# A change to a kernel

A Trainium2 kernel in raw Bass. Each change is traced through the code before it is run; then its result is given, and at the end why.

## The inputs

From the reference program:

~~~python
kernel_name = 'mk_decoder_postln_d1_seqx_r2_098e56'
~~~

The reference program's inputs, by name, type and shape:

~~~text
x: float32 [4, 1024, 512]
ctx_1024: float32 [4, 1024, 512]
mask_BxSxS2_ik1: int32 [4, 1024, 1024]
L0_attn_Wa: float32 [512, 16]
L0_attn_ba: float32 [16]
L0_attn_We: float32 [512, 16]
L0_attn_be: float32 [16]
L0_attn_Wi: float32 [512, 512]
L0_attn_Wo: float32 [512, 512]
L0_attn_Wv: float32 [512, 512]
L0_attn_Wout: float32 [512, 512]
L0_attn_chi: float32 [16]
L0_attn_beta_p: float32 [16]
L0_attn_iv_p: float32 [16]
L0_attn_ov_p: float32 [16]
L0_xattn_Wq: float32 [512, 512]
L0_xattn_bq: float32 [512]
L0_xattn_Wk: float32 [512, 512]
L0_xattn_bk: float32 [512]
L0_xattn_Wv: float32 [512, 512]
L0_xattn_bv: float32 [512]
L0_xattn_Wo: float32 [512, 512]
L0_xattn_bo: float32 [512]
L0_ffn_sim_matrix: float32 [512, 16]
L0_ffn_gates: float32 [16]
L0_ffn_q_proj: float32 [16, 512, 64]
L0_ffn_k_proj: float32 [16, 512, 64]
L0_ffn_v_proj: float32 [16, 512, 64]
L0_ffn_o_proj: float32 [16, 64, 512]
~~~

## The kernel

This version passes the check below. Parts that the changes do not touch are left out, as marked.

~~~python
import math
from contextlib import ExitStack
import concourse.bass as bass
from concourse import mybir
P = 128
B, S, D, H = 4, 1024, 512, 16
DH = D // H
KT = D // P
TT = S // P
CH = 512
NC_ = S // CH
HALF = TT // NC_
PAIRS = H // 2
VW = DH + 2
EPS = 1e-5
SCALE = DH ** -0.5
MASKED = -57344.0 * 16384.0
ABSENT = -1e8
STACK_DMAS = 6
SLOTS = 3
PRING = 4
ALU = mybir.AluOpType
ACT = mybir.ActivationFunctionType
AX = mybir.AxisListType
# ... lines 25 to 29 left out
def attention_steps(masked):
    smax = lambda p: [("smax", p, h, t, c) for h in range(2) for t in range(TT) for c in range(NC_)]
    steps = [("Q", g, c) for g in range(KT) for c in range(NC_)]
# ... lines 33 to 40 left out
    for n, step in enumerate(rest):
# ... lines 42 to 49 left out
    GAPS = 4
# ... lines 51 to 93 left out
def attention(nc, masked, io):
    steps = attention_steps(masked)
    uses = [s for s in steps if s[0] not in ("st", "pv")]
    PER = len(uses) // 2
# ... lines 98 to 100 left out
    with ctx:
# ... lines 102 to 104 left out
        ctx.enter_context(nc.sbuf_tensor(f"arena{int(masked)}", [P, size], mybir.dt.uint8))
        start = -(-base // 64) * 64
        wide = {F32: 4, F32R: 4, BF16: 2, FP8: 1, I32: 4}
        def sb(name, shape, dt=F32, at=None):
            n = wide[dt]
            for k in shape[1:]:
                n *= k
            if at is None:
                at = start + used[0]
                used[0] += -(-n // 64) * 64
                assert used[0] + 64 <= size, (name, used[0], size)
            t = nc.alloc_sbuf_tensor_at(f"{name}_{int(masked)}", shape, dt, offset=at)
            place[name] = at
            return t
        place = {}
        sem = lambda n: ctx.enter_context(nc.semaphore(f"{n}_{int(masked)}"))
# ... lines 121 to 134 left out
        eye = sb("eye", [P, P])
# ... lines 136 to 155 left out
            ones = sb("ones", [P, 1])
# ... lines 157 to 172 left out
        psum = lambda n, shape: ctx.enter_context(nc.psum_tensor(f"{n}_{int(masked)}", shape, F32))
# ... lines 174 to 180 left out
        work_full = [sem(f"work_full{b}") for b in range(2)]
        work_free = [sem(f"work_free{b}") for b in range(2)]
        stage_full = [sem(f"stage_full{b}") for b in range(2)]
        stage_free = sem("stage_free")
# ... lines 185 to 229 left out
        NCH = len(chunks)
        upto = lambda what: max(n for n, c in enumerate(chunks) if c[0] == what) + 1
        def chunk_parts(what, k):
            if what in ("x", "x2"):
                return x_hi[:, k, :], x_lo[:, k, :]
            w = w1 if what in ("wq", "wv") else w0
            half = lambda part: w[:, part, 2 * k:2 * k + 2, :].rearrange("p k n -> p (k n)")
            return half(0), half(1)
        def wait_full(eng, i, step):
            n = use_no[step]
            eng.wait_ge(work_full[n % 2], i * PER + n // 2 + 1)
            return work[n % 2], work_free[n % 2]
        def alone(eng):
            eng.sem_inc(apart, 1)
        def chunks_of(what):
            return [n for n in range(NCH) if chunks[n][0] == what]
        SHARED = len([c for c in chunks if c[0] in shared])
        def nth_in_slot(n):
            return len([m for m in range(n + 1) if m % 2 == n % 2])
        def wait_place(eng, i, what):
            if what == "wq":
                eng.wait_ge(pv_done, 1 + i * PAIRS * TT)
            else:
                eng.wait_ge(proj_done, 1 + i * 4 + 1)
            eng.wait_ge(chunk_ready, i * NCH + chunks_of(what)[0])
# ... lines 255 to 317 left out
                def max_row(p):
                    sp.wait_ge(mrow_ready, i * PAIRS + p + 1)
                    alone(sp)
                    sp.dma_start(stack[3 * DH:3 * DH + 1, p % SLOTS, 0:2, :].bitcast(F32),
                                 mrow[:, :].bitcast(F32)).then_inc(mrow_in[p % SLOTS], 16)
# ... lines 323 to 343 left out
            def split(raw, hi, lo):
                pool.tensor_scalar(hi, raw, 1.0, 0.0, ALU.mult, ALU.add)
                pool.drain()
                return pool.tensor_tensor(lo, raw, hi.bitcast(F32), ALU.subtract)
# ... lines 348 to 435 left out
        def _(pe):
            pe.wait_ge(setup, 3)
            pe.wait_ge(const_in, 16 * (7 if masked else 27))
            with pe.Fori(0, B) as i:
                def parts(out, hi_l, lo_l, hi_r, lo_r):
                    for k in range(KT):
                        for n, (a, b) in enumerate(((hi_l, hi_r), (hi_l, lo_r), (lo_l, hi_r))):
                            last = pe.matmul(out, a(k), b(k), start=(k == 0 and n == 0),
                                             stop=(k == KT - 1 and n == 2))
                    return last
                def smax_ready(p):
                    s = p % SLOTS
                    pe.wait_ge(stacked[s], (i * len(pair_slots[s]) + pair_slots[s].index(p) + 1) * STACK_DMAS * 16)
                for step in steps:
# ... lines 450 to 493 left out
                    if kind in ("Q", "K"):
                        _, g, c = step
                        w = w1 if kind == "Q" else w0
                        if g == 0 and c == 0:
                            pe.wait_ge(chunk_ready, i * NCH + (upto("wq") if kind == "Q" else
                                                               before_group0))
                        last = parts(bank[:, :], lambda k: w[:, 0, k, g * P:(g + 1) * P],
# ... lines 501 to 503 left out
                    elif kind == "V":
                        t = step[1]
                        if t == 0:
                            pe.wait_ge(chunk_ready, i * NCH + upto("wv"))
                        last = parts(bank[:, :], lambda k: x_hi[:, k, t * P:(t + 1) * P],
                                     lambda k: x_lo[:, k, t * P:(t + 1) * P],
# ... lines 510 to 555 left out
                    elif kind == "RZ":
                        pe.wait_ge(vm_ready, i + 1)
                        pe.wait_ge(chunk_ready, i * NCH + upto("wo"))
                        last = parts(bank[:, :], lambda k: vm[:, 0, k, :], lambda k: vm[:, 1, k, :],
                                     lambda k: w0[:, 0, k, :], lambda k: w0[:, 1, k, :])
                    elif kind == "out":
                        t = step[1]
                        if t == 0:
                            pe.wait_ge(chunk_ready, i * NCH + upto("wo"))
                        pe.wait_ge(ct_split, 1 + i * TT + t + 1)
                        last = parts(bank[:, :], lambda k: qk[:, t % 4, k * P:(k + 1) * P],
# ... lines 567 to 574 left out
                    elif kind == "pad":
                        last = pe.matmul(bank[0:2 * TT, 0:P], mm[:, :], neg_eye[:, :], start=True, stop=True)
                    last.then_inc(work_full[n % 2], 1)
                    if step in (("Q", KT - 1, NC_ - 1), ("K", KT - 1, NC_ - 1), ("V", TT - 1), ("out", TT - 1)):
                        pe.drain().then_inc(proj_done, 1)
# ... lines 580 to 582 left out
        def _(act):
# ... lines 584 to 593 left out
            with act.Fori(0, B) as i:
                def split_hi(what):
                    wait_place(act, i, what)
                    alone(act)
                    for n in chunks_of(what):
                        act.wait_ge(stage_full[n % 2], (i * (NCH // 2) + nth_in_slot(n)) * 16)
                        act.activation(chunk_parts(*chunks[n])[0], stage[:, n % 2, :], ACT.Copy).then_inc(hi_split, 1)
                def load_mask_pieces(src, pieces):
                    for n in pieces:
                        t, c = n // NC_ % TT, n % NC_
                        act.wait_ge(mstage_free, 1 + i * 2 * NC_ * TT + max(n - 1, 0))
                        alone(act)
                        act.dma_start(mstage[:, n % 2, :],
                                      src[bass.ds(i, 1), t * P:(t + 1) * P, c * CH:(c + 1) * CH]
                                      .rearrange("b p s -> (b p) s")).then_inc(mstage_full[n % 2], 16)
                for step in steps:
# ... lines 610 to 614 left out
                    if kind in ("Q", "K"):
# ... lines 616 to 629 left out
                        else:
                            act.activation(dst, bank[:, :], ACT.Copy).then_inc(free, 1)
                    elif kind == "EX":
                        c = step[1]
# ... lines 634 to 636 left out
                    elif kind == "mneg":
                        bank, free = wait_full(act, i, step)
                        p = step[1]
                        if p > 0:
                            s = (p - 1) % SLOTS
                            act.wait_ge(mrow_in[s], (i * len(pair_slots[s]) + pair_slots[s].index(p - 1) + 1) * 16)
                        act.activation(mrow[:, :], bank[0:2 * TT, 0:P], ACT.Copy).then_inc(free, 1)
                        act.drain().then_inc(mrow_ready, 1)
                    elif kind == "apx":
                        bank, free = wait_full(act, i, step)
                        _, p, c = step
                        act.wait_ge(u_ready, 1 + (i * PAIRS + p) * NC_)
                        act.activation(apx[:, c, :], bank[:, :], ACT.Copy).then_inc(free, 1)
                        act.drain().then_inc(apx_ready, 1)
                    elif kind == "RZ":
                        bank, free = wait_full(act, i, step)
                        act.activation(rz[:, :], bank[:, :], ACT.Copy).then_inc(free, 1)
                        act.drain().then_inc(rz_ready, 1)
                    elif kind == "pad":
# ... lines 656 to 666 left out
                    elif kind == "xt":
                        t = step[1]
                        if t == 0:
                            for c in range(NC_):
                                half = slice(c * HALF, (c + 1) * HALF)
                                act.wait_ge(var_ready, i * NC_ + c + 1)
                                act.activation(sd[:, half], tmp[:, half], ACT.Sqrt).then_inc(sd_ready, 1)
                        if t == TT - 1:
                            act.wait_ge(x_ready, i * TT + TT)
# ... lines 676 to 679 left out
                        act.activation(xts[:, :, t * P:(t + 1) * P], bank[:, :].rearrange("p (k n) -> p k n", k=KT),
                                       ACT.Copy).then_inc(free, 1)
                        if t % HALF == HALF - 1:
                            c = t // HALF
# ... lines 684 to 691 left out
        def _(dve):
# ... lines 693 to 729 left out
            with dve.Fori(0, B) as i:
                def take_sums(p):
                    alone(dve)
                    dve.drain()
                    dve.wait_ge(pv_done, 1 + i * PAIRS * TT + (p + 1) * TT)
                    for c in range(NC_):
                        if masked:
                            dve.tensor_copy(u[:, c, :], acc[:, c, :]).then_inc(u_ready, 1)
                        else:
                            dve.wait_ge(apx_ready, (i * PAIRS + p) * NC_ + c + 1)
                            dve.tensor_tensor(u[:, c, :], acc[:, c, :], apx[:, c, :], ALU.mult).then_inc(u_ready, 1)
                def split_lo(what):
                    wait_place(dve, i, what)
                    alone(dve)
                    for j, n in enumerate(chunks_of(what)):
                        hi, lo = chunk_parts(*chunks[n])
                        dve.wait_ge(hi_split, i * SHARED + (len(chunks_of("wq")) if what == "x2" else 0) + j + 1)
                        alone(dve)
                        dve.tensor_tensor(lo, stage[:, n % 2, :], hi.bitcast(F32), ALU.subtract)\
                           .then_inc(stage_free, 1)
                        dve.drain().then_inc(chunk_ready, 1)
                def maxima(p):
                    if p > 0:
                        n = use_no[("mneg", p - 1)]
                        dve.wait_ge(work_full[n % 2], i * PER + n // 2 + 1)
                    alone(dve)
                    dve.drain()
# ... lines 757 to 766 left out
                for step in steps:
# ... lines 768 to 786 left out
                    if kind == "V":
# ... lines 788 to 790 left out
                        if masked:
                            dve.tensor_tensor(v_ext[:, t, :, 0:DH], val,
                                              bv[:, :].rearrange("p (h d) -> p h d", h=H), ALU.add).then_inc(free, 1)
                        else:
                            dve.tensor_tensor(v_ext[:, t, :, 0:DH], val,
                                              gate[:, t, :].unsqueeze(2).to_broadcast([P, H, DH]),
                                              ALU.mult).then_inc(free, 1)
                    elif kind == "EX":
                        bank, free = wait_full(dve, i, step)
                        c = step[1]
                        z = gate_t[0:2 * H, c * CH:(c + 1) * CH]
                        dve.tensor_scalar(z, bank[0:2 * H, :], bsm[:, 0:1], -87.0, ALU.add, ALU.max).then_inc(free, 1)
                        dve.drain().then_inc(gate_sum, 1)
                        dve.wait_ge(gate_exp, i * NC_ + c + 1)
# ... lines 805 to 815 left out
                    elif kind == "smax":
# ... lines 817 to 824 left out
                        else:
                            dve.tensor_reduce(mx[:, p % 2, j:j + 1], bank[:, :], AX.X, ALU.max).then_inc(free, 1)
                        if (h, t, c) == (1, TT - 1, NC_ - 1):
                            maxima(p)
# ... lines 829 to 862 left out
                    elif kind == "out":
                        t = step[1]
                        bank, free = wait_full(dve, i, step)
                        if t == 0:
                            dve.wait_ge(res_in, i * 16 + 16)
                        dve.tensor_tensor(y[:, t, :], bank[:, :], y[:, t, :], ALU.add).then_inc(free, 1)
                        dve.drain()
                        dve.bn_stats(stats[:, :], y[:, t, :])
# ... lines 871 to 873 left out
                        if t == HALF or t == TT - 1:
                            half = slice(c * HALF, (c + 1) * HALF)
                            dve.drain()
                            dve.tensor_scalar(tmp[:, half], mv[:, half, 1], EPS, None, ALU.add).then_inc(var_ready, 1)
                        if t in (HALF + 1, TT - 1):
                            dve.wait_ge(sd_ready, i * NC_ + c + 1)
# ... lines 880 to 887 left out
                            dve.tensor_scalar(sd[:, half], sd[:, half], -0.5, 1.5, ALU.mult, ALU.add)
                            dve.drain()
                            dve.tensor_tensor(rstd[:, half], rstd[:, half], sd[:, half], ALU.mult)
                            dve.drain()
                        if t > HALF:
                            ready = range((t - HALF - 1) * 2, (t - HALF) * 2) if t < TT - 1 else range(HALF, TT)
                            for q in ready:
                                dve.tensor_scalar(y[:, q, :], y[:, q, :], mv[:, q, 0:1], rstd[:, q:q + 1],
                                                  ALU.subtract, ALU.mult).then_inc(x_ready, 1)
E = 16
HD = 64
WIDE = E * HD
FK = WIDE // P
RING = 8
INV = HD ** -0.5
def ffn_steps():
    steps = [("SQ",), ("LT", 0), ("LT", 1), ("LG",)] + [("proj", w, t) for w in range(6) for t in range(TT)]
    steps += [("turn", n) for n in range(TT // 2)]
    halves = lambda qt: range(1 if qt < TT // 2 else 2)
    for n in range(TT + 2):
        if 2 <= n:
            steps += [("mixed_t", n - 2, g) for g in range(2)]
        if n < TT:
            steps += [("score", n, c) for c in halves(n)]
        if 1 <= n <= TT:
            steps += [("prob_t", n - 1, c) for c in halves(n - 1)]
        if 2 <= n:
            steps.append(("out", n - 2))
        if 1 <= n <= TT:
            steps.append(("pv", n - 1))
    while len(steps) % RING:
        steps.append(("pad", len(steps) % RING))
    return steps
def expert_layer(nc, io):
    steps = ffn_steps()
    PER = len(steps) // RING
    use_no = {s: n for n, s in enumerate(steps)}
    ctx = ExitStack()
    with ctx:
# ... lines 927 to 929 left out
        ctx.enter_context(nc.sbuf_tensor("arena_e", [P, size], mybir.dt.uint8))
        def sb(name, shape, dt=F32, at=None):
            n = 4
            for k in shape[1:]:
                n *= k
            if at is None:
                at = start + used[0]
                used[0] += -(-n // 64) * 64
                assert used[0] + 64 <= size, (name, used[0], size)
            place[name] = at
            return nc.alloc_sbuf_tensor_at(f"{name}_e", shape, dt, offset=at)
        place = {}
        sem = lambda n: ctx.enter_context(nc.semaphore(f"{n}_e"))
        w_in = sb("w_in", [P, 6, 2, KT, CH], F32R)
        w_out = sb("w_out", [P, 2, FK, D], F32R)
        x = sb("x", [P, 2, KT, S], F32R)
        prob = sb("prob", [P, 2, S], at=place["x"])
        mixed_t = sb("mixed_t", [P, 2, FK, P], F32R, at=place["x"] + 8 * S)
        prob_t = sb("prob_t", [P, TT, P])
        y = sb("y", [P, TT, D])
        w_stage = sb("w_stage", [P, 2, KT, CH], at=place["y"])
        weighted = sb("weighted", [P, 2, CH])
        mixed = sb("mixed", [P, E, HD], at=place["weighted"])
        lg_t = sb("lg_t", [E, S], at=place["weighted"])
        part = sb("part", [P, HD])
        qkv = sb("qkv", [P, 3, TT, HD])
        q_t = sb("q_t", [HD, S])
        k_t = sb("k_t", [HD, S])
        eye = sb("eye", [P, P])
        causal = sb("causal", [P, P])
        lower = sb("lower", [P, E, E])
        squares = sb("squares", [P, 2, S], at=place["q_t"])
        sim_raw = sb("sim_raw", [P, KT, E])
        sim_sq = sb("sim_sq", [P, KT, E])
        sim = sb("sim", [P, 2, KT, E], F32R)
        ones = sb("ones", [P, P])
        norm = sb("norm", [P, 4, E])
        gates = sb("gates", [P, E])
        lg = sb("lg", [P, TT, E])
        rw = sb("rw", [P, TT, E])
        pick = sb("pick", [P, TT, E])
        beats = sb("beats", [P, TT, E, E], at=place["q_t"])
        small = sb("small", [P, 10, TT])
        nmax = sb("nmax", [P, TT, 2])
# ... lines 974 to 979 left out
        rstd = sb("rstd", [P, TT])
        tmp = sb("tmp", [P, TT])
        bank_of = [ctx.enter_context(nc.psum_tensor(f"work{b}_e", [P, CH], F32)) for b in range(RING)]
        const_in = sem("const_in")
        setup = sem("setup")
        apart = sem("apart")
        norm_sem = sem("norm_sem")
        work_full = [sem(f"work_full{b}") for b in range(RING)]
        work_free = [sem(f"work_free{b}") for b in range(RING)]
        stage_full = [sem(f"stage_full{b}") for b in range(2)]
        stage_free = sem("stage_free")
        w_hi = sem("w_hi")
        w_ready = sem("w_ready")
        x_over = sem("x_over")
        x_raw = sem("x_raw")
        x_hi = sem("x_hi")
        squared = sem("squared")
        squares_used = sem("squares_used")
        scores_done = sem("scores_done")
        sums_in = sem("sums_in")
        lt_ready = sem("lt_ready")
        x_ready = sem("x_ready")
        proj_done = sem("proj_done")
        res_in = sem("res_in")
        roots = sem("roots")
        lg_ready = sem("lg_ready")
        exp_ready = sem("exp_ready")
        qkv_ready = sem("qkv_ready")
        turned_in = sem("turned_in")
        masked_in = sem("masked_in")
        prob_ready = sem("prob_ready")
        prob_t_ready = sem("prob_t_ready")
        mixed_ready = sem("mixed_ready")
        hi_ready = sem("hi_ready")
        lo_ready = sem("lo_ready")
        var_ready = sem("var_ready")
        sd_ready = sem("sd_ready")
        y_ready = sem("y_ready")
        stored = sem("stored")
        w_chunks = [w_in[:, w, :, :, :] for w in range(6)]
        w_chunks += [w_out[:, :, n * KT:(n + 1) * KT, :] for n in range(FK // KT)]
        NW = len(w_chunks)
        halves = lambda qt: range(1 if qt < TT // 2 else 2)
        keys = lambda qt, c: min(CH, (qt + 1) * P - c * CH)
        scored = lambda qt: sum(len(halves(q)) for q in range(qt + 1))
        SC = scored(TT - 1)
        def wait_full(eng, i, step):
            n = use_no[step]
            eng.wait_ge(work_full[n % RING], i * PER + n // RING + 1)
            return bank_of[n % RING], work_free[n % RING]
        def alone(eng):
            eng.sem_inc(apart, 1)
        block = ctx.enter_context(nc.Block("experts"))
        @block.sync
        def _(sp):
            for t, src in ((eye, io["eye"]), (causal, io["causal"])):
                sp.dma_start(t[:, :], src).then_inc(const_in, 16)
            sp.dma_start(lower[:, :, :], io["lower"].partition_broadcast(P)).then_inc(const_in, 16)
            sp.dma_start(gates[:, :], io["gates"].partition_broadcast(P)).then_inc(const_in, 16)
            sp.dma_start(sim_raw[:, :, :], io["sim"].rearrange("(k p) e -> p k e", p=P)).then_inc(const_in, 16)
            def load_x(i):
                sp.dma_start(x[:, 1, :, :].bitcast(F32), io["src_t"][bass.ds(i, 1), :, :]
                             .rearrange("b (k p) s -> p (b k) s", p=P)).then_inc(x_raw, 16)
            def load_res(i):
                sp.dma_start(y[:, :, :], io["res"][bass.ds(i, 1), :, :].rearrange("b (t p) d -> p (b t) d", p=P))\
                  .then_inc(res_in, 16)
            def store(i):
                sp.dma_start(io["out"][bass.ds(i, 1), :, :].rearrange("b (t p) d -> p (b t) d", p=P), y[:, :, :])\
                  .then_inc(stored, 16)
            for n in range(NW):
                if n == 1:
                    load_x(0)
                if n >= 2:
                    sp.wait_ge(stage_free, n - 1)
                if n < 6:
                    src = io[("wq", "wk", "wv")[n // 2]][:, (n % 2) * CH:(n % 2 + 1) * CH]
                else:
                    src = io["wo"][(n - 6) * D:(n - 5) * D, :]
                sp.dma_start(w_stage[:, n % 2, :, :], src.rearrange("(k p) n -> p k n", p=P))\
                  .then_inc(stage_full[n % 2], 16)
            sp.wait_ge(stage_free, NW)
            load_res(0)
            sp.wait_ge(setup, 3)
            with sp.Fori(0, B - 1) as i:
                sp.wait_ge(proj_done, i + 1)
                alone(sp)
                load_x(i + 1)
                sp.wait_ge(y_ready, i * TT + TT)
                alone(sp)
                store(i)
                sp.wait_ge(stored, 1 + (i + 1) * 16)
                alone(sp)
                load_res(i + 1)
            sp.wait_ge(y_ready, B * TT)
            store(B - 1)
            sp.wait_ge(stored, 1 + B * 16)
        @block.gpsimd
        def _(pool):
            for count in (*work_free, x_over, squares_used, scores_done, stored):
                pool.sem_inc(count, 1)
            pool.drain().then_inc(setup, 1)
            pool.wait_ge(setup, 3)
            with pool.Fori(0, B) as i:
                pool.wait_ge(scores_done, 1 + i)
                pool.wait_ge(x_raw, i * 16 + 16)
                alone(pool)
                for k in range(KT):
                    if k >= 2:
                        pool.wait_ge(squares_used, 1 + i * KT + k - 1)
                        alone(pool)
                    raw = x[:, 1, k, :].bitcast(F32)
                    pool.tensor_tensor(squares[:, k % 2, :], raw, raw, ALU.mult).then_inc(squared, 1)
        @block.tensor
        def _(pe):
# ... lines 1094 to 1099 left out
            with pe.Fori(0, B) as i:
                def parts(out, hi_l, lo_l, hi_r, lo_r, tiles=KT):
                    for k in range(tiles):
                        for n, (a, b) in enumerate(((hi_l, hi_r), (hi_l, lo_r), (lo_l, hi_r))):
                            last = pe.matmul(out, a(k), b(k), start=(k == 0 and n == 0),
                                             stop=(k == tiles - 1 and n == 2))
                    return last
                for n, step in enumerate(steps):
                    kind = step[0]
                    bank = bank_of[n % RING]
                    pe.wait_ge(work_free[n % RING], 1 + i * PER + n // RING)
                    if kind == "SQ":
                        for k in range(KT):
                            pe.wait_ge(squared, i * KT + k + 1)
                            alone(pe)
                            for t in range(TT):
                                last = pe.matmul(bank[:, k * TT + t:k * TT + t + 1], squares[:, k % 2, t * P:(t + 1) * P],
                                                 ones[:, 0:1], start=True, stop=True)
                            pe.drain().then_inc(squares_used, 1)
                    elif kind == "LT":
                        c = step[1]
                        pe.wait_ge(x_ready, (i + 1) * KT)
                        last = parts(bank[0:E, :], lambda k: sim[:, 0, k, :], lambda k: sim[:, 1, k, :],
                                     lambda k: x[:, 0, k, c * CH:(c + 1) * CH],
                                     lambda k: x[:, 1, k, c * CH:(c + 1) * CH])
                    elif kind == "LG":
                        pe.wait_ge(lt_ready, i + 1)
                        for t in range(TT):
                            last = pe.matmul(bank[:, t * E:(t + 1) * E], lg_t[:, t * P:(t + 1) * P], eye[0:E, 0:E],
                                             start=True, stop=True)
                    elif kind == "proj":
                        _, w, t = step
                        if t == 0:
                            pe.wait_ge(w_ready, w + 1)
                        last = parts(bank[:, :], lambda k: x[:, 0, k, t * P:(t + 1) * P],
                                     lambda k: x[:, 1, k, t * P:(t + 1) * P],
                                     lambda k: w_in[:, w, 0, k, :], lambda k: w_in[:, w, 1, k, :])
                    elif kind == "turn":
                        if step[1] == 0:
                            pe.wait_ge(qkv_ready, i + 1)
                        alone(pe)
                        for j in range(2):
                            for part_ in range(2):
# ... lines 1143 to 1150 left out
                    elif kind == "prob_t":
                        _, qt, c = step
                        pe.wait_ge(prob_ready, i * SC + scored(qt) - len(halves(qt)) + c + 1)
                        for j in range(keys(qt, c) // P):
                            last = pe.transpose(bank[:, j * P:(j + 1) * P],
# ... lines 1156 to 1169 left out
                    elif kind == "out":
                        qt = step[1]
                        pe.wait_ge(lo_ready, (i * TT + qt + 1) * 2)
                        if qt == 0:
                            pe.wait_ge(w_ready, NW)
                        last = parts(bank[:, :], lambda k: mixed_t[:, 0, k, :], lambda k: mixed_t[:, 1, k, :],
                                     lambda k: w_out[:, 0, k, :], lambda k: w_out[:, 1, k, :], FK)
                    elif kind == "pad":
                        last = pe.matmul(bank[:, 0:P], ones[:, :], eye[:, :], start=True, stop=True)
                    (pe.drain() if kind == "SQ" else last).then_inc(work_full[n % RING], 1)
                    if step == ("proj", 5, TT - 1):
                        pe.drain().then_inc(proj_done, 1)
                    if step == ("score", TT - 1, 1):
                        pe.drain().then_inc(scores_done, 1)
                    if step == ("out", TT - 1):
                        pe.drain().then_inc(x_over, 1)
        @block.scalar
        def _(act):
            act.wait_ge(norm_sem, 3)
            act.activation(norm[:, 1, :], norm[:, 0, :], ACT.Sqrt)
            act.drain()
            act.activation(norm[:, 2, :], gates[:, :], ACT.Exp, scale=-1.0)
            act.drain().then_inc(norm_sem, 1)
            act.wait_ge(setup, 3)
            for n, w in enumerate(w_chunks):
                act.wait_ge(stage_full[n % 2], 16 * (n // 2 + 1))
                act.activation(w[:, 0, :, :], w_stage[:, n % 2, :, :], ACT.Copy).then_inc(w_hi, 1)
            with act.Fori(0, B) as i:
                act.wait_ge(x_over, 1 + i)
                act.wait_ge(x_raw, i * 16 + 16)
                alone(act)
                for k in range(KT):
                    act.activation(x[:, 0, k, :], x[:, 1, k, :].bitcast(F32), ACT.Copy).then_inc(x_hi, 1)
                for step in steps:
                    kind = step[0]
                    if kind == "SQ":
                        act.wait_ge(sums_in, i + 1)
                        act.activation(small[:, 1, :], small[:, 0, :], ACT.Sqrt)
                        act.drain().then_inc(roots, 1)
                    elif kind == "LT":
                        bank, free = wait_full(act, i, step)
                        c = step[1]
                        act.activation(lg_t[:, c * CH:(c + 1) * CH], bank[0:E, :], ACT.Copy).then_inc(free, 1)
                        if c == 1:
                            act.drain().then_inc(lt_ready, 1)
                    elif kind == "LG":
                        act.wait_ge(lg_ready, i + 1)
                        act.activation(pick[:, :, :], pick[:, :, :], ACT.Exp)
                        act.drain().then_inc(exp_ready, 1)
                    elif kind == "turn":
                        n = step[1]
                        bank, free = wait_full(act, i, step)
                        act.activation(q_t[:, 2 * n * P:(2 * n + 2) * P], bank[0:HD, 0:2 * P], ACT.Copy)
                        act.activation(k_t[:, 2 * n * P:(2 * n + 2) * P], bank[0:HD, 2 * P:4 * P], ACT.Copy)\
                           .then_inc(free, 1)
                        if n == TT // 2 - 1:
# ... lines 1226 to 1234 left out
                    elif kind == "prob_t":
                        _, qt, c = step
                        bank, free = wait_full(act, i, step)
                        act.activation(prob_t[:, c * 4:c * 4 + keys(qt, c) // P, :].rearrange("p k n -> p (k n)"),
                                       bank[:, 0:keys(qt, c)], ACT.Copy).then_inc(free, 1)
                        if c == halves(qt)[-1]:
                            act.drain().then_inc(prob_t_ready, 1)
                    elif kind == "mixed_t":
                        _, qt, g = step
                        n = use_no[step]
                        act.wait_ge(work_full[n % RING], i * PER + n // RING + 1)
                        act.activation(mixed_t[:, 0, g * 4:g * 4 + 4, :].rearrange("p k n -> p (k n)"),
                                       bank_of[n % RING][:, :], ACT.Copy)
# ... lines 1248 to 1251 left out
                        act.drain().then_inc(free, 1)
                    if step in (("out", HALF), ("out", TT - 1)):
                        c = step[1] // (TT - 1)
                        half = slice(c * HALF, (c + 1) * HALF)
                        act.wait_ge(var_ready, i * NC_ + c + 1)
                        act.activation(sd[:, half], tmp[:, half], ACT.Sqrt).then_inc(sd_ready, 1)
        @block.vector
        def _(dve):
            dve.memset(ones[:, :], 1.0)
            dve.wait_ge(const_in, 16 * 5)
            dve.tensor_tensor(sim_sq[:, :, :], sim_raw[:, :, :], sim_raw[:, :, :], ALU.mult)
            dve.drain().then_inc(setup, 1)
            dve.engine_nop().then_inc(setup, 1)
            dve.engine_nop().then_inc(norm_sem, 1)
            dve.wait_ge(norm_sem, 2)
            dve.tensor_copy(norm[:, 0, :], bank_of[0][:, 0:E])
            dve.tensor_scalar(gates[:, :], gates[:, :], -87.0, None, ALU.max)
            dve.drain().then_inc(norm_sem, 1)
            dve.wait_ge(norm_sem, 4)
            def better_root(out, sq, root, hold):
                dve.tensor_scalar(root, root, 1e-12, None, ALU.max)
                dve.drain()
                dve.reciprocal(hold, root)
                dve.drain()
                dve.tensor_tensor(hold, hold, sq, ALU.mult)
                dve.drain()
                dve.tensor_tensor(hold, hold, root, ALU.add)
                dve.drain()
                dve.tensor_scalar(out, hold, 0.5, 1e-12, ALU.mult, ALU.max)
                dve.drain()
            better_root(norm[:, 1, :], norm[:, 0, :], norm[:, 1, :], norm[:, 3, :])
            dve.reciprocal(norm[:, 1, :], norm[:, 1, :])
            dve.drain()
            dve.tensor_tensor(sim_sq[:, :, :], sim_raw[:, :, :], norm[:, 1, :].unsqueeze(1).to_broadcast([P, KT, E]),
                              ALU.mult)
            dve.tensor_scalar(norm[:, 2, :], norm[:, 2, :], 1.0, None, ALU.add)
            dve.drain()
            dve.reciprocal(gates[:, :], norm[:, 2, :])
            dve.tensor_copy(sim[:, 0, :, :], sim_sq[:, :, :])
            dve.drain()
            dve.tensor_tensor(sim[:, 1, :, :], sim_sq[:, :, :], sim[:, 0, :, :].bitcast(F32), ALU.subtract)
            dve.drain().then_inc(norm_sem, 1)
            for n, w in enumerate(w_chunks):
                dve.wait_ge(w_hi, n + 1)
                dve.tensor_tensor(w[:, 1, :, :], w_stage[:, n % 2, :, :], w[:, 0, :, :].bitcast(F32), ALU.subtract)\
                   .then_inc(stage_free, 1)
                dve.drain().then_inc(w_ready, 1)
            with dve.Fori(0, B) as i:
                for k in range(KT):
                    dve.wait_ge(x_hi, i * KT + k + 1)
                    dve.wait_ge(squared, i * KT + k + 1)
                    alone(dve)
                    lo = x[:, 1, k, :]
                    dve.tensor_tensor(lo, lo.bitcast(F32), x[:, 0, k, :].bitcast(F32), ALU.subtract)
                    dve.drain().then_inc(x_ready, 1)
                for step in steps:
                    kind = step[0]
                    if kind == "SQ":
                        bank, free = wait_full(dve, i, step)
                        dve.tensor_reduce(small[:, 0, :], bank[:, 0:KT * TT].rearrange("p (k t) -> p t k", k=KT), AX.X,
                                          ALU.add).then_inc(free, 1)
                        dve.drain().then_inc(sums_in, 1)
                    elif kind == "LG":
                        bank, free = wait_full(dve, i, step)
                        dve.wait_ge(roots, i + 1)
                        alone(dve)
                        better_root(small[:, 1, :], small[:, 0, :], small[:, 1, :], small[:, 2, :])
                        dve.reciprocal(small[:, 1, :], small[:, 1, :])
                        dve.drain()
                        dve.tensor_tensor(lg[:, :, :], bank[:, 0:TT * E].rearrange("p (t e) -> p t e", t=TT),
                                          small[:, 1, :].unsqueeze(2).to_broadcast([P, TT, E]), ALU.mult)\
                           .then_inc(free, 1)
                        dve.drain()
                        dve.tensor_tensor(lg[:, :, :], lg[:, :, :], gates[:, :].unsqueeze(1).to_broadcast([P, TT, E]),
                                          ALU.subtract)
                        dve.drain()
                        for t in range(TT):
                            me = lg[:, t, :].unsqueeze(2).to_broadcast([P, E, E])
                            other = lg[:, t, :].unsqueeze(1).to_broadcast([P, E, E])
# ... lines 1331 to 1424 left out
                    elif kind == "mixed_t":
# ... lines 1426 to 1429 left out
                        dve.tensor_tensor(dst(1), bank_of[n % RING][:, :], dst(0).bitcast(F32), ALU.subtract)\
                           .then_inc(work_free[n % RING], 1)
                        dve.drain().then_inc(lo_ready, 1)
                    elif kind == "out":
                        t = step[1]
                        bank, free = wait_full(dve, i, step)
                        if t == 0:
                            dve.wait_ge(res_in, i * 16 + 16)
                            alone(dve)
                        dve.tensor_tensor(y[:, t, :], bank[:, :], y[:, t, :], ALU.add).then_inc(free, 1)
                        dve.drain()
                        dve.bn_stats(stats[:, :], y[:, t, :])
# ... lines 1442 to 1444 left out
                        if t == HALF or t == TT - 1:
                            half = slice(c * HALF, (c + 1) * HALF)
                            dve.drain()
                            dve.tensor_scalar(tmp[:, half], mv[:, half, 1], EPS, None, ALU.add).then_inc(var_ready, 1)
                        if t in (HALF + 1, TT - 1):
                            dve.wait_ge(sd_ready, i * NC_ + c + 1)
# ... lines 1451 to 1462 left out
                        if t > HALF:
                            ready = range((t - HALF - 1) * 2, (t - HALF) * 2) if t < TT - 1 else range(HALF, TT)
                            for q in ready:
                                dve.tensor_scalar(y[:, q, :], y[:, q, :], mv[:, q, 0:1], rstd[:, q:q + 1],
                                                  ALU.subtract, ALU.mult).then_inc(y_ready, 1)
def constants():
    import numpy as np
    eye = np.eye(P, dtype=np.float32)
# ... lines 1471 to 1486 left out
def turned(a, axes):
    import numpy as np
    return np.ascontiguousarray(np.transpose(a, axes))
def program(nc, ins, out):
    scratch = lambda name, shape: nc.dram_tensor(name, shape, F32).ap()
# ... lines 1492 to 1495 left out
        wv=ins["L0_attn_Wv"], wo=ins["L0_attn_Wout"], wo_swapped=ins["Wout_swapped"],
# ... lines 1497 to 1507 left out
        wk=ins["k_proj_t"], wv=ins["v_proj_t"], wo=ins["o_proj"], out=out, eye=ins["eye"],
        causal=ins["causal"], lower=ins["lower"]))
def kernel(**inputs):
# ... lines 1511 to 1530 left out
    ins = {name: nc.dram_tensor(name, a.shape, mybir.dt.from_np(a.dtype), kind="ExternalInput").ap()
           for name, a in arrays.items()}
    out = nc.dram_tensor("out", (B, S, D), F32, kind="ExternalOutput").ap()
# ... lines 1534 to 1537 left out
~~~

## The check

Each version is built for the chip and then run in the instruction-level simulator with its race detector on. The run must end, and the outputs must be finite and agree with the reference within bounds. A version can fail by a data race, a semaphore race, a deadlock, NaN or inf, wrong values, a read of memory that it has not written, or a refusal by the build. The simulator fills memory that was never written with NaN and refuses most reads of bytes that still belong to an earlier tile.

## Change 1, to the kernel above

~~~diff
--- before.py
+++ after.py
@@ -894,6 +894,8 @@
                             for q in ready:
                                 dve.tensor_scalar(y[:, q, :], y[:, q, :], mv[:, q, 0:1], rstd[:, q:q + 1],
                                                   ALU.subtract, ALU.mult).then_inc(x_ready, 1)
+SUM = 32
+WS, WK = 4, 2
 E = 16
 HD = 64
 WIDE = E * HD
@@ -901,20 +903,20 @@
 RING = 8
 INV = HD ** -0.5
 def ffn_steps():
-    steps = [("SQ",), ("LT", 0), ("LT", 1), ("LG",)] + [("proj", w, t) for w in range(6) for t in range(TT)]
+    steps = [("SQ", 0), ("SQ", 1), ("LT", 0), ("LT", 1), ("LG",)] + [("proj", w, t) for w in range(6) for t in range(TT)]
     steps += [("turn", n) for n in range(TT // 2)]
     halves = lambda qt: range(1 if qt < TT // 2 else 2)
     for n in range(TT + 2):
         if 2 <= n:
             steps += [("mixed_t", n - 2, g) for g in range(2)]
+        if 1 <= n <= TT:
+            steps += [("prob_t", n - 1, c) for c in halves(n - 1)]
         if n < TT:
             steps += [("score", n, c) for c in halves(n)]
         if 1 <= n <= TT:
-            steps += [("prob_t", n - 1, c) for c in halves(n - 1)]
+            steps.append(("pv", n - 1))
         if 2 <= n:
             steps.append(("out", n - 2))
-        if 1 <= n <= TT:
-            steps.append(("pv", n - 1))
     while len(steps) % RING:
         steps.append(("pad", len(steps) % RING))
     return steps
@@ -947,10 +949,10 @@
         mixed_t = sb("mixed_t", [P, 2, FK, P], F32R, at=place["x"] + 8 * S)
         prob_t = sb("prob_t", [P, TT, P])
         y = sb("y", [P, TT, D])
-        w_stage = sb("w_stage", [P, 2, KT, CH], at=place["y"])
+        w_stage = sb("w_stage", [P, WS, WK, CH], at=place["y"])
         weighted = sb("weighted", [P, 2, CH])
         mixed = sb("mixed", [P, E, HD], at=place["weighted"])
-        lg_t = sb("lg_t", [E, S], at=place["weighted"])
+        lg_t = sb("lg_t", [SUM + 1, S], at=place["weighted"])
         part = sb("part", [P, HD])
         qkv = sb("qkv", [P, 3, TT, HD])
         q_t = sb("q_t", [HD, S])
@@ -986,7 +988,7 @@
         norm_sem = sem("norm_sem")
         work_full = [sem(f"work_full{b}") for b in range(RING)]
         work_free = [sem(f"work_free{b}") for b in range(RING)]
-        stage_full = [sem(f"stage_full{b}") for b in range(2)]
+        stage_full = [sem(f"stage_full{b}") for b in range(WS)]
         stage_free = sem("stage_free")
         w_hi = sem("w_hi")
         w_ready = sem("w_ready")
@@ -996,7 +998,6 @@
         squared = sem("squared")
         squares_used = sem("squares_used")
         scores_done = sem("scores_done")
-        sums_in = sem("sums_in")
         lt_ready = sem("lt_ready")
         x_ready = sem("x_ready")
         proj_done = sem("proj_done")
@@ -1016,8 +1017,8 @@
         sd_ready = sem("sd_ready")
         y_ready = sem("y_ready")
         stored = sem("stored")
-        w_chunks = [w_in[:, w, :, :, :] for w in range(6)]
-        w_chunks += [w_out[:, :, n * KT:(n + 1) * KT, :] for n in range(FK // KT)]
+        w_chunks = [w_in[:, w, :, k:k + WK, :] for w in range(6) for k in range(0, KT, WK)]
+        w_chunks += [w_out[:, :, k:k + WK, :] for k in range(0, FK, WK)]
         NW = len(w_chunks)
         halves = lambda qt: range(1 if qt < TT // 2 else 2)
         keys = lambda qt, c: min(CH, (qt + 1) * P - c * CH)
@@ -1047,16 +1048,18 @@
                 sp.dma_start(io["out"][bass.ds(i, 1), :, :].rearrange("b (t p) d -> p (b t) d", p=P), y[:, :, :])\
                   .then_inc(stored, 16)
             for n in range(NW):
-                if n == 1:
+                if n == WS:
                     load_x(0)
-                if n >= 2:
-                    sp.wait_ge(stage_free, n - 1)
-                if n < 6:
-                    src = io[("wq", "wk", "wv")[n // 2]][:, (n % 2) * CH:(n % 2 + 1) * CH]
+                if n >= WS:
+                    sp.wait_ge(stage_free, n - WS + 1)
+                w, k = n // (KT // WK), n % (KT // WK) * WK
+                if w < 6:
+                    src = io[("wq", "wk", "wv")[w // 2]][k * P:(k + WK) * P, (w % 2) * CH:(w % 2 + 1) * CH]
                 else:
-                    src = io["wo"][(n - 6) * D:(n - 5) * D, :]
-                sp.dma_start(w_stage[:, n % 2, :, :], src.rearrange("(k p) n -> p k n", p=P))\
-                  .then_inc(stage_full[n % 2], 16)
+                    k = (n - 6 * KT // WK) * WK
+                    src = io["wo"][k * P:(k + WK) * P, :]
+                sp.dma_start(w_stage[:, n % WS, :, :], src.rearrange("(k p) n -> p k n", p=P))\
+                  .then_inc(stage_full[n % WS], 16)
             sp.wait_ge(stage_free, NW)
             load_res(0)
             sp.wait_ge(setup, 3)
@@ -1108,14 +1111,18 @@
                     kind = step[0]
                     bank = bank_of[n % RING]
                     pe.wait_ge(work_free[n % RING], 1 + i * PER + n // RING)
-                    if kind == "SQ":
+                    if step == ("SQ", 1):
                         for k in range(KT):
                             pe.wait_ge(squared, i * KT + k + 1)
                             alone(pe)
-                            for t in range(TT):
-                                last = pe.matmul(bank[:, k * TT + t:k * TT + t + 1], squares[:, k % 2, t * P:(t + 1) * P],
-                                                 ones[:, 0:1], start=True, stop=True)
+                            for c in range(NC_):
+                                last = pe.matmul(bank_of[n - 1 + c][SUM:SUM + 32, :], ones[:, 0:32],
+                                                 squares[:, k % 2, c * CH:(c + 1) * CH],
+                                                 start=(k == 0), stop=(k == KT - 1), skip_group_check=True)
                             pe.drain().then_inc(squares_used, 1)
+                        pe.drain().then_inc(work_full[n - 1], 1)
+                    elif kind == "SQ":
+                        continue
                     elif kind == "LT":
                         c = step[1]
                         pe.wait_ge(x_ready, (i + 1) * KT)
@@ -1125,12 +1132,14 @@
                     elif kind == "LG":
                         pe.wait_ge(lt_ready, i + 1)
                         for t in range(TT):
-                            last = pe.matmul(bank[:, t * E:(t + 1) * E], lg_t[:, t * P:(t + 1) * P], eye[0:E, 0:E],
-                                             start=True, stop=True)
+                            pe.matmul(bank[:, t * E:(t + 1) * E], lg_t[0:E, t * P:(t + 1) * P], eye[0:E, 0:E],
+                                      start=True, stop=True)
+                            last = pe.matmul(bank[:, TT * E + t:TT * E + t + 1], lg_t[SUM:SUM + 1, t * P:(t + 1) * P],
+                                             ones[SUM:SUM + 1, 0:1], start=True, stop=True)
                     elif kind == "proj":
                         _, w, t = step
                         if t == 0:
-                            pe.wait_ge(w_ready, w + 1)
+                            pe.wait_ge(w_ready, (w + 1) * KT // WK)
                         last = parts(bank[:, :], lambda k: x[:, 0, k, t * P:(t + 1) * P],
                                      lambda k: x[:, 1, k, t * P:(t + 1) * P],
                                      lambda k: w_in[:, w, 0, k, :], lambda k: w_in[:, w, 1, k, :])
@@ -1176,7 +1185,7 @@
                                      lambda k: w_out[:, 0, k, :], lambda k: w_out[:, 1, k, :], FK)
                     elif kind == "pad":
                         last = pe.matmul(bank[:, 0:P], ones[:, :], eye[:, :], start=True, stop=True)
-                    (pe.drain() if kind == "SQ" else last).then_inc(work_full[n % RING], 1)
+                    last.then_inc(work_full[n % RING], 1)
                     if step == ("proj", 5, TT - 1):
                         pe.drain().then_inc(proj_done, 1)
                     if step == ("score", TT - 1, 1):
@@ -1192,8 +1201,8 @@
             act.drain().then_inc(norm_sem, 1)
             act.wait_ge(setup, 3)
             for n, w in enumerate(w_chunks):
-                act.wait_ge(stage_full[n % 2], 16 * (n // 2 + 1))
-                act.activation(w[:, 0, :, :], w_stage[:, n % 2, :, :], ACT.Copy).then_inc(w_hi, 1)
+                act.wait_ge(stage_full[n % WS], 16 * (n // WS + 1))
+                act.activation(w[:, 0, :, :], w_stage[:, n % WS, :, :], ACT.Copy).then_inc(w_hi, 1)
             with act.Fori(0, B) as i:
                 act.wait_ge(x_over, 1 + i)
                 act.wait_ge(x_raw, i * 16 + 16)
@@ -1203,16 +1212,20 @@
                 for step in steps:
                     kind = step[0]
                     if kind == "SQ":
-                        act.wait_ge(sums_in, i + 1)
-                        act.activation(small[:, 1, :], small[:, 0, :], ACT.Sqrt)
-                        act.drain().then_inc(roots, 1)
+                        bank, free = wait_full(act, i, step)
+                        c = step[1]
+                        act.activation(lg_t[SUM:SUM + 1, c * CH:(c + 1) * CH], bank[SUM:SUM + 1, :],
+                                       ACT.Copy).then_inc(free, 1)
                     elif kind == "LT":
                         bank, free = wait_full(act, i, step)
                         c = step[1]
-                        act.activation(lg_t[:, c * CH:(c + 1) * CH], bank[0:E, :], ACT.Copy).then_inc(free, 1)
+                        act.activation(lg_t[0:E, c * CH:(c + 1) * CH], bank[0:E, :], ACT.Copy).then_inc(free, 1)
                         if c == 1:
                             act.drain().then_inc(lt_ready, 1)
                     elif kind == "LG":
+                        bank, free = wait_full(act, i, step)
+                        act.activation(small[:, 1, :], bank[:, TT * E:TT * E + TT], ACT.Sqrt)
+                        act.drain().then_inc(roots, 1)
                         act.wait_ge(lg_ready, i + 1)
                         act.activation(pick[:, :, :], pick[:, :, :], ACT.Exp)
                         act.drain().then_inc(exp_ready, 1)
@@ -1293,7 +1306,7 @@
             dve.drain().then_inc(norm_sem, 1)
             for n, w in enumerate(w_chunks):
                 dve.wait_ge(w_hi, n + 1)
-                dve.tensor_tensor(w[:, 1, :, :], w_stage[:, n % 2, :, :], w[:, 0, :, :].bitcast(F32), ALU.subtract)\
+                dve.tensor_tensor(w[:, 1, :, :], w_stage[:, n % WS, :, :], w[:, 0, :, :].bitcast(F32), ALU.subtract)\
                    .then_inc(stage_free, 1)
                 dve.drain().then_inc(w_ready, 1)
             with dve.Fori(0, B) as i:
@@ -1306,13 +1319,9 @@
                     dve.drain().then_inc(x_ready, 1)
                 for step in steps:
                     kind = step[0]
-                    if kind == "SQ":
+                    if kind == "LG":
                         bank, free = wait_full(dve, i, step)
-                        dve.tensor_reduce(small[:, 0, :], bank[:, 0:KT * TT].rearrange("p (k t) -> p t k", k=KT), AX.X,
-                                          ALU.add).then_inc(free, 1)
-                        dve.drain().then_inc(sums_in, 1)
-                    elif kind == "LG":
-                        bank, free = wait_full(dve, i, step)
+                        dve.tensor_copy(small[:, 0, :], bank[:, TT * E:TT * E + TT])
                         dve.wait_ge(roots, i + 1)
                         alone(dve)
                         better_root(small[:, 1, :], small[:, 0, :], small[:, 1, :], small[:, 2, :])
~~~

### Trace

1. The diff, in order.
 - Constants `SUM`, `WS`, `WK` are added.
 - `ffn_steps` gets two SQ steps, puts `prob_t` before `score`, and puts `pv` before `out`.
 - `w_stage` becomes [P,4,2,512] and `lg_t` becomes [33,S].
 - There are four `stage_full` semaphores, `sums_in` goes, and weight chunks cover two k-tiles.
 - The SP load loop is reindexed, with `load_x(0)` at n == 4.
 - PE SQ accumulates into partitions 32..63 of banks 0 and 1, and PE LG adds a K=1 matmul per t into columns 128..135.
 - The `w_ready` count changes, and the SQ drain increment is replaced.
 - ACT SQ copies row 32, and ACT LG reads the bank for Sqrt.
 - DVE loses SQ, and DVE LG copies the sums from the bank.

2. Weight staging. Old bytes are 2·4·512·4 = 16384 and new bytes are 4·2·512·4 = 16384, equal to `y` at 8·512·4. NW = 12 + 4 = 16.
 - n=0: w=0, k=0, rows 0..255. n=1: k=2, rows 256..511. n=11: w=5, k=2. n=12: w=6, and k=(12-12)·2=0. n=15: k=6, rows 768..1023. These match `w_chunks`.
 - Slot reuse: n=4 waits `stage_free` ≥ 1 and n=15 waits ≥ 12, meaning chunk 11 is consumed. DVE's subtract follows `w_hi`, so ACT has also read that chunk.
 - `stage_full[n % WS]` is expected at 16·(n//4+1), with one DMA in flight per semaphore. That agrees with the Trainium skill's DMA page, which asks for one semaphore per in-flight slot.
 - PE projections wait 2(w+1), so 12 for w=5, and `out` waits 16. The counts match.

3. Step count. Old: 4+48+4+56 = 112, PER 14, no pads. New: 5+48+4+56 = 113, so seven pads give 120 and PER 15. Does anyone free the pads' banks? The PE pad branch is printed. On ACT, after the `mixed_t` copy, four lines are left out before `act.drain().then_inc(free, 1)`. The printed `mixed_t` lines fetch `n` directly and bind no `free`, and DVE frees the `mixed_t` bank. That drain therefore fits a pad branch, whose text is partly unseen. The printed lines show no missing release. `ones` and `eye` supply full [P,P] operands.

4. SQ semaphores. n=0 waits `work_free[0]`, then `continue`s. n=1 waits `work_free[1]`, and the matmuls write `bank_of[n - 1 + c]`, that is banks 0 and 1. `pe.drain().then_inc(work_full[n - 1], 1)` raises `work_full[0]`; `last.then_inc` raises `work_full[1]` from the final c=1 matmul. ACT frees both. Each therefore gets 15 rises per batch. Pool at k=2 waits `squares_used` ≥ 2 + 4i, met by PE's first drain, and at k=3 by the second. No cycle appears.

5. SQ values. `ones[:, 0:32]` gives M=32 at output partition 32, a legal column tile, and N=512 fp32 fills one bank. `start=(k == 0)` clears bits of quadrant 1 in each of two different banks, so the interleaved groups do not clear one another. Row 32 holds the sum over 512 features. ACT reads only row 32, which was written.

6. `lg_t`. Rows 0..15 are written at LT and row 32 at SQ; rows 16..31 are never read. `act.drain().then_inc(lt_ready, 1)` covers both, and PE LG waits for it. The overlay with `weighted` and `mixed` now reaches 33 partitions and an earlier write in the batch. ACT has waited `x_over`, which PE raises after the previous batch's `out`, which follows its `mixed_t` reads. The earlier write is ordered. PE's reads of row 32 end with the last LG matmul, whose increment DVE awaits.

7. Reordered attention. Iteration n runs mixed_t(n-2), prob_t(n-1), score(n), pv(n-1), out(n-2). prob_t(n-1) needs score(n-1), from the previous iteration. pv(n-1) needs this iteration's `prob_t` copies, and out(n-2) needs mixed_t(n-2). The single `prob_t` buffer is rewritten by ACT after `work_full` of prob_t(n-1), which PE issues after pv(n-2); the tensor page states that matmuls complete in program order. `mixed` is rewritten at DVE pv(n-1), after PE mixed_t(n-2). ACT at out(4) waits DVE's `var_ready`; DVE reaches it after pv(5), whose `prob_t` ACT has already served. No deadlock results.

8. DVE without SQ. `beats` overlays `squares`. DVE's LG waits on a PE matmul issued after all SQ matmuls, and it waited on `squared` earlier, so pool writes and PE reads are past. `small[:, 0, :]` is copied, and the first reader in `better_root` comes after drains. `roots` still rises once per batch. No printed line still uses `sums_in`.

9. LG bank, n=4, bank 4. ACT: `wait_full`, then `act.activation(small[:, 1, :], bank[:, TT * E:TT * E + TT], ACT.Sqrt)`. DVE: `wait_full`, then `dve.tensor_copy(small[:, 0, :], bank[:, TT * E:TT * E + TT])`, and only then `dve.wait_ge(roots, i + 1)`. Both engines leave on the same value, `work_full[4]` ≥ 15i+1, and read columns 128..135 on all 128 partitions. Is there a line between the two reads? `roots` is raised after the ACT read, but DVE waits for it after its own copy. `lg_ready` is awaited by ACT after Sqrt. Neither separates them. The later DVE multiply from the bank is behind `roots`, so only the copy is exposed. The Trainium skill's PSUM page counts a ScalarE read against a VectorE read of one bank and quadrant as a collision, with wrong data returned. Before the change only DVE read this bank.

10. LG on PE. For each t, `lg_t[0:E, ...]` sits on partitions 0..15, row tile 0, and `lg_t[SUM:SUM + 1, ...]` sits on partition 32, row tile 32. Both write bank 4 on all four quadrants, back to back with no wait. The same PSUM page says different row tiles may not write one bank at once and leaves the ordering to software; single-column outputs can give silently wrong sums. Is there a drain between them? None is printed. Whether the two run concurrently depends on the array tiling that the builder picks, so this is a second, less certain conflict of the same kind.

11. Weighing. Staging, counts, overlays and the new order close. The unordered ACT and DVE reads of bank 4 occur in every batch, with both engines released by one increment. The PE row-tile pair falls in the same class. The doubt is whether the detector counts read against read. The unseen pad lines weigh less. The forecast is a PSUM bank conflict at LG in the first batch.

Verdict before the run: it fails with a data race (chance of passing: 33 in 100).

### Result

The version failed with a data race.

~~~text
PsumBankConflict: PSUM bank conflict (core 0): PE WRITE(work4_e) and the earlier PE WRITE(work4_e) both use PSUM bank 4, partitions 0-31, and nothing orders them: the earlier instruction is PE instruction #12889 and engine PE is only synchronized with PE instructions through #12888. PSUM collision: two Tensor Engine matmuls from different row tiles (stationary operands at SBUF partitions 0 and 32, tiling mode 32x128) write the same PSUM bank quadrant (partitions 0-127 and 0-127) without ordering. The PE array runs different row tiles of one tiling mode concurrently; on trn2 this is NRT error 1004 (PSUM_COLLISION) at 4 or more fp32 columns per matmul and silently wrong sums at 1-2 columns.
Prior Instruction I-12717 :  PE Matmult wait:S[lt_ready_e]>=R[PE_tmp_12684] out=[dt.float32@work4_e_set:[[512, 128], [1, 16]]] in=[dt.float32@eye_e_12486_set:[[128, 16], [1, 16]], dt.float32@lg_t_e_12481_set:[[1024, 16], [1, 128]]] start_tensor_calc=True stop_tensor_calc=True tile_size=(32, 128) tile_position=(0, 0) 
Current Instruction I-12718 :  PE Matmult out=[dt.float32@work4_e_set+128:[[512, 128], [1, 1]]] in=[dt.float32@ones_e_12493_set+4096:[[128, 1], [1, 1]], dt.float32@lg_t_e_12481_set+32768:[[1024, 1], [1, 128]]] start_tensor_calc=True stop_tensor_calc=True tile_size=(32, 128) tile_position=(32, 0) 
~~~

## Trying a fix

Step 10: I-12717 reads `lg_t` at tile position (0, 0), I-12718 at (32, 0), both into `work4_e`, unordered. Completion of the `E`-row matmuls must be awaited before the `SUM` ones. Step 9's ACT and DVE reads need the same cure: the copy belongs behind `roots`.

~~~diff
--- before.py
+++ after.py
@@ -998,4 +998,5 @@
         squared = sem("squared")
         squares_used = sem("squares_used")
+        logits_done = sem("logits_done")
         scores_done = sem("scores_done")
         lt_ready = sem("lt_ready")
@@ -1135,4 +1136,7 @@
                             pe.matmul(bank[:, t * E:(t + 1) * E], lg_t[0:E, t * P:(t + 1) * P], eye[0:E, 0:E],
                                       start=True, stop=True)
+                        pe.drain().then_inc(logits_done, 1)
+                        pe.wait_ge(logits_done, i + 1)
+                        for t in range(TT):
                             last = pe.matmul(bank[:, TT * E + t:TT * E + t + 1], lg_t[SUM:SUM + 1, t * P:(t + 1) * P],
                                              ones[SUM:SUM + 1, 0:1], start=True, stop=True)
@@ -1322,7 +1326,7 @@
                     if kind == "LG":
                         bank, free = wait_full(dve, i, step)
-                        dve.tensor_copy(small[:, 0, :], bank[:, TT * E:TT * E + TT])
                         dve.wait_ge(roots, i + 1)
                         alone(dve)
+                        dve.tensor_copy(small[:, 0, :], bank[:, TT * E:TT * E + TT])
                         better_root(small[:, 1, :], small[:, 0, :], small[:, 1, :], small[:, 2, :])
                         dve.reciprocal(small[:, 1, :], small[:, 1, :])
~~~

All eight row-tile-0 matmuls finish before the first at row 32, and DVE touches bank 4 only after ACT's drained read. `logits_done` rises once per batch, so `i + 1` matches, and PE waits only on its own earlier drain. The copied sums are first read behind two drains in `better_root`. One more semaphore is taken. The remaining risk is a hidden fault in the pads or the reordered attention. Chance of passing: 80 in 100.

The patched version passed the check.

The run confirms that, with PE waiting on `logits_done` and the DVE copy behind `roots`, the check passes; the patched version was not run on a chip. The patch cures the row-tile fault and keeps the change whole. It gives up any overlap of the two matmul groups, and of the DVE copy with ACT's Sqrt. The PE hunk was never run without the DVE hunk, so whether the check needs the DVE hunk is not proven. No other printed place shows the slip.

## Why change 1 failed

The deciding rule is on the Trainium skill's PSUM page and in the message: different row tiles of one tiling mode may not write one bank and quadrant at once, and software must order them. Being on one queue does not suffice. Before the change every LG matmul took `lg_t` and `eye` from partition 0, so one row tile wrote the bank.

A chip can be harmed too: the PSUM page measured error 1004 at 4 or more columns and silently wrong sums at 1-2. The exact mix of 16 and 1 columns was not run there.

The trace in hindsight. The forecast verdict was right. The trace ranked an unreported pair first: step 9's ACT and DVE reads led, while the reported PE pair was step 10's "second, less certain conflict".

Step 10 left the conflict open with "depends on the array tiling that the builder picks". The row position follows the operands' start partitions, 0 and 32, as the tensor page states; the tiling mode, 32x128 for both matmuls, is printed only in the message.

Step 9's pair was not reported. Read against read collides by the PSUM page, and nothing printed orders the two in the failing version. The patched version orders them, since DVE copies only after waiting `roots`. Whether the checker flags that pair was not run.

Step 3's pad release rested on left-out lines, and step 7's `mixed` rewrite on unseen `pv` code.

To carry over. When a change adds a matmul with a short contraction starting at another partition group beside one that writes the same PSUM bank and quadrant, compare the start partitions of the operands: different row tiles of one tiling mode need an explicit order or separate banks or quadrants, since queue order alone does not protect them.
